# A change to a kernel

A Trainium2 kernel in Tile for eight cores. Each change is traced through the code before it is run; then its result is given, and at the end why.

## The inputs

From the reference program:

~~~python
kernel_name = 'mk_adaln_d1_jaxref_r8_efa4a6'
~~~

The reference program's inputs, by name, type and shape, before any split over the cores:

~~~text
L0_attn_x: bfloat16 [2, 1024, 256]
L0_attn_g_norm: bfloat16 [256]
L0_attn_Wq: bfloat16 [256, 2048]
L0_attn_Wkv: bfloat16 [256, 256]
L0_attn_Wout: bfloat16 [2048, 256]
L0_attn_g_out: bfloat16 [256]
L0_ffn_router_w: bfloat16 [8, 256]
L0_ffn_w1: bfloat16 [8, 352, 256]
L0_ffn_w2: bfloat16 [8, 256, 176]
L0_c: bfloat16 [2, 256]
L0_wmod: bfloat16 [256, 1536]
~~~

## The kernel

This version passes the check below.

~~~python
import concourse.tile as tile
import concourse.bass as bass
from concourse import mybir
from concourse.masks import make_identity
BF = mybir.dt.bfloat16
F16 = mybir.dt.float16
F32 = mybir.dt.float32
U32 = mybir.dt.uint32
AF = mybir.ActivationFunctionType
OP = mybir.AluOpType
AX = mybir.AxisListType
ET = mybir.EngineType
_ALL = ("core_a", "core_b", "hbm")
GROUPS = [list(range(8))]
def input_shard_spec():
    return {
        "L0_attn_x": (None, _ALL, None),
        "L0_ffn_w1": (_ALL, None, None),
        "L0_ffn_w2": (_ALL, None, None),
    }
def kernel(tc, ins, outs):
    nc = tc.nc
    from contextlib import ExitStack
    with ExitStack() as ctx:
        sb = ctx.enter_context(tc.sbuf_pool(name="sb", bufs=1))
        wk = ctx.enter_context(tc.sbuf_pool(name="wk", bufs=2))
        dram = ctx.enter_context(tc.tile_pool(name="dram", bufs=1, space=bass.MemoryType.DRAM))
        psS = ctx.enter_context(tc.psum_pool(name="psS", bufs=3))
        psO = ctx.enter_context(tc.psum_pool(name="psO", bufs=2))
        psM = ctx.enter_context(tc.psum_pool(name="psM", bufs=3))
        modd = dram.tile([4, 2, 256], F32, name="modd")
        every = [sb.tile([128, 8, 258], F16, name=f"every{b}") for b in range(2)]
        W1 = sb.tile([128, 4, 1408], BF, name="W1")
        W2d = dram.tile([8, 2, 88, 256], BF, name="W2d")
        fall = [sb.tile([128, 8, 258], BF, name="fall0")]
        fhalf = [sb.tile([64, 8, 256], BF, name=f"fhalf{i}") for i in range(2)]
        fslow = [sb.tile([128, 8, 256], BF, name=f"fslow{b}") for b in range(2)]
        cc = ctx.enter_context(tc.collective(
            replica_groups=GROUPS, sems=9,
            shared_outs=[every[0][:], every[1][:], W1[:], W2d[:], fall[0][:], *(t[:] for t in fhalf), fslow[0][:], fslow[1][:]]))
        _body(tc, nc, ins, outs[0], sb, wk, psS, psO, psM, every, W1, W2d, modd, fall, fhalf, fslow, cc)
def _body(tc, nc, ins, out, sb, wk, psS, psO, psM, every, W1, W2d, modd, fall, fhalf, fslow, cc):
    from contextlib import ExitStack
    order = ExitStack()
    order.enter_context(tc.manual_schedule(engines={ET.PE, ET.Activation, ET.DVE, ET.Pool, ET.SP}))
    x_d, wmod_d, c_d = ins["L0_attn_x"], ins["L0_wmod"], ins["L0_c"]
    V, S, G, PE = nc.vector, nc.scalar, nc.gpsimd, nc.tensor
    def pm(shape, dt=F32, name="pm"):
        return psM.tile(shape, dt, tag="pm", name=name)
    def pS(shape, dt=F32, name="s"):
        return psS.tile(shape, dt, tag="s", name=name)
    def pO(shape, dt=F32, name="o"):
        return psO.tile(shape, dt, tag="o", name=name)
    x = sb.tile([128, 2, 256], BF, name="x")
    nc.sync.dma_start(out=x[:], in_=x_d.rearrange("b p c -> p b c"))
    cT = sb.tile([128, 2, 2], BF, name="cT")
    nc.scalar.dma_start(out=cT[:], in_=c_d.rearrange("b (k p) -> p b k", p=128))
    wm0 = sb.tile([128, 2, 512], BF, name="wm0")
    wmr = wmod_d.rearrange("(k p) n -> p k n", p=128)
    for cols in (slice(256, 512), slice(0, 256)):
        nc.sync.dma_start(out=wm0[:, :, cols], in_=wmr[:, :, cols])
    gn = sb.tile([128, 2], BF, name="gn")
    nc.sync.dma_start(out=gn[:], in_=ins["L0_attn_g_norm"].rearrange("(k p) -> p k", p=128))
    wkv = sb.tile([128, 2, 256], BF, name="wkv")
    nc.sync.dma_start(out=wkv[:], in_=ins["L0_attn_Wkv"].rearrange("(k p) n -> p k n", p=128))
    wq = sb.tile([128, 2, 2048], BF, name="wq")
    wqr = ins["L0_attn_Wq"].rearrange("(k p) n -> p k n", p=128)
    for i in range(2):
        nc.sync.dma_start(out=wq[:, :, 1024 * i:1024 * i + 1024], in_=wqr[:, :, 1024 * i:1024 * i + 1024])
    w1o = sb.tile([88, 4, 256], BF, name="w1o")
    nc.sync.dma_start(out=w1o[:], in_=ins["L0_ffn_w1"][0].rearrange("(t p) c -> p t c", p=88))
    w2o = sb.tile([128, 2, 176], BF, name="w2o")
    nc.sync.dma_start(out=w2o[:], in_=ins["L0_ffn_w2"][0].rearrange("(t p) c -> p t c", p=128))
    rw8 = sb.tile([8, 256], BF, name="rw8")
    nc.sync.dma_start(out=rw8[:], in_=ins["L0_ffn_router_w"][:, :])
    go = sb.tile([128, 2], BF, name="go")
    nc.sync.dma_start(out=go[:], in_=ins["L0_attn_g_out"].rearrange("(k p) -> p k", p=128))
    dz = sb.tile([128, 512], BF, name="dz")
    V.memset(dz[:], 0.0)
    mhalf = sb.tile([128, 4], F32, name="mhalf")
    V.memset(mhalf[:], -0.5)
    send = [sb.tile([128, 258], F16, name=f"send{b}") for b in range(2)]
    for b in range(2):
        V.memset(send[b][:, 256:258], 1.0)
    warm = sb.tile([128, 1], F32, name="warm")
    S.activation(out=warm[:], in_=dz[:, 0:1], func=AF.Tanh)
    idb = sb.tile([128, 128], BF, name="idb")
    make_identity(nc, idb[:])
    idh = sb.tile([128, 128], F16, name="idh")
    V.tensor_copy(idh[:], idb[:])
    iota8 = sb.tile([128, 8], F32, name="iota8")
    G.iota(iota8[:], [[1, 8]], base=0, channel_multiplier=0, allow_small_or_imprecise_dtypes=True)
    ones = sb.tile([128, 1], BF, name="ones")
    V.memset(ones[:], 1.0)
    dps = pS([128, 512], name="dummy")
    def dummies(n, w=512):
        for _ in range(n):
            PE.matmul(dps[:, 0:w], dz[:, 0:128], dz[:, 0:w], start=True, stop=True)
    dummies(6)
    def stats(src, name):
        st = sb.tile([128, 6], F32, name="st_" + name)
        V.bn_stats(st[:], src)
        mv = sb.tile([128, 2], F32, name="mv_" + name)
        V.bn_aggr(mv[:], st[:])
        return mv
    def rsq(out_ap, src, eps):
        n = src.shape[-1]
        e = wk.tile([128, n], F32, name="rsq_e", bufs=6)
        V.tensor_scalar(e[:], src, eps, None, OP.add)
        G.tensor_tensor(out_ap, e[:], mhalf[:, 0:n], OP.pow)
    r1 = [sb.tile([128, 1], F32, name=f"r1_{b}") for b in range(2)]
    xc = [sb.tile([128, 256], F32, name=f"xc{b}") for b in range(2)]
    st0 = sb.tile([128, 6], F32, name="st_h1_0")
    V.bn_stats(st0[:], x[:, 0, :])
    th = sb.tile([128, 2, 2], F32, name="th")
    S.activation(out=th[:], in_=cT[:], func=AF.Tanh, scale=0.5)
    chc = sb.tile([128, 2, 2], F32, name="chc")
    V.tensor_scalar(chc[:], cT[:], 0.5, None, OP.mult)
    mv0 = sb.tile([128, 2], F32, name="mv_h1_0")
    V.bn_aggr(mv0[:], st0[:])
    sc = sb.tile([128, 2, 2], F16, name="sc")
    V.scalar_tensor_tensor(sc[:], th[:], 1.0, chc[:], OP.add, OP.mult)
    rsq(r1[0][:], mv0[:, 1:2], 1e-5)
    V.tensor_scalar(xc[0][:], x[:, 0, :], mv0[:, 0:1], None, OP.subtract)
    def mod_mm(dst, b, w, col):
        for k in range(2):
            PE.matmul(dst, sc[:, b, k:k + 1].to_broadcast([128, 128]), w[:, k, col:col + dst.shape[-1]],
                      start=(k == 0), stop=(k == 1))
    CA = [None, None]
    SA = [None, None]
    for b in range(2):
        al = pO if b == 0 else pS
        CA[b] = al([128, 256], name=f"ca{b}")
        mod_mm(CA[b][:], b, wm0, 256)
        SA[b] = al([128, 256], name=f"sa{b}")
        mod_mm(SA[b][:], b, wm0, 0)
    dummies(6, 256)
    xnT = [[sb.tile([128, 128], F16, name=f"xnT{b}{k}") for k in range(2)] for b in range(2)]
    epsk = [sb.tile([128, 1], F32, name=f"epsk{b}") for b in range(2)]
    epsq = [sb.tile([128, 1], F32, name=f"epsq{b}") for b in range(2)]
    r2 = [sb.tile([128, 1], F32, name=f"r2_{b}") for b in range(2)]
    z = [sb.tile([128, 256], F32, name=f"z{b}") for b in range(2)]
    hh = [sb.tile([128, 256], F32, name=f"h{b}") for b in range(2)]
    hs = [sb.tile([128, 1], F32, name=f"hs{b}") for b in range(2)]
    xn = [sb.tile([128, 256], F16, name=f"xn{b}") for b in range(2)]
    def z_op(b):
        V.scalar_tensor_tensor(z[b][:], CA[b][:], 1.0, xc[b][:], OP.add, OP.mult)
    def h_op(b):
        V.scalar_tensor_tensor(hh[b][:], z[b][:], r1[b][:], SA[b][:], OP.mult, OP.add, accum_out=hs[b][:])
    def hs_op(b):
        V.tensor_scalar(hs[b][:], hs[b][:], 1.0 / 256, None, OP.mult)
    def xn_op(b):
        V.tensor_scalar(xn[b][:], hh[b][:], hs[b][:], None, OP.subtract)
    gnf = sb.tile([128, 2], F32, name="gnf")
    def xnT_op(b):
        tp = [pm([128, 128], F16, name=f"xnT_ps{k}") for k in range(2)]
        for k in range(2):
            PE.transpose(tp[k][:], xn[b][:, k * 128:(k + 1) * 128], idh[:])
        S.activation(out=xnT[b][0][:], in_=tp[0][:], func=AF.Copy, scale=gnf[:, 0:1])
        V.tensor_scalar(xnT[b][1][:], tp[1][:], gnf[:, 1:2], None, OP.mult)
    def h_stats(b):
        h_stats2(b, stats(hh[b][:], f"h2_{b}"))
    def h_stats2(b, mv):
        rsq(r2[b][:], mv[:, 1:2], 1e-5)
        V.tensor_scalar(epsk[b][:], mv[:, 1:2], 1e-5, 6.25e-14, OP.add, OP.mult)
        V.tensor_scalar(epsq[b][:], mv[:, 1:2], 1e-5, 2.0 ** -12 * 1e-12, OP.add, OP.mult)
    KV = [None, None]
    RK = [sb.tile([128, 1], F32, name=f"rk{b}") for b in range(2)]
    ssk = [sb.tile([128, 1], F32, name=f"ssk{b}") for b in range(2)]
    kn = [sb.tile([128, 128], F16, name=f"kn{b}") for b in range(2)]
    def kv_mm(b):
        KV[b] = pm([128, 256], name="kv_ps")
        for k in range(2):
            PE.matmul(KV[b][:], xnT[b][k][:], wkv[:, k, :], start=(k == 0), stop=(k == 1))
        sqk = sb.tile([128, 128], F32, name=f"sqk{b}")
        S.activation(out=sqk[:], in_=KV[b][:, 0:128], func=AF.Square, scale=0.25, accum_out=ssk[b][:])
    def v_op(b):
        V.tensor_scalar(send[b][:, 128:256], KV[b][:, 128:256], r2[b][:], None, OP.mult)
    ok = sb.tile([128, 48], F32, name="ok")
    def k_check(b):
        V.scalar_tensor_tensor(send[b][:, 257:258], ssk[b][:], RK[b][:], RK[b][:], OP.mult, OP.mult)
    def q_check(b, j, ss, r):
        c = ok[:, 16 * b + 4 * j:16 * b + 4 * j + 4]
        G.tensor_tensor(c, ss, r, OP.mult)
        G.tensor_tensor(c, c, r, OP.mult)
    def kn_op(b):
        V.tensor_scalar(kn[b][:], KV[b][:, 0:128], RK[b][:], None, OP.mult)
    def kT_op(b):
        kt = pm([128, 128], F16, name="kT_ps")
        PE.transpose(kt[:], kn[b][:], idh[:])
        V.tensor_copy(send[b][:, 0:128], kt[:])
    def head_send(b):
        cc.remote_dma_broadcast_einops(every[b][:], send[b][:], remote_sem=cc.sems[b], repeat="R p f -> S p R f")
        cc.wait_inc(cc.sems[b], 16, acquire=[every[b][:]])
    qT = [[sb.tile([128, 4, 128], F16, name=f"qT{b}{j}") for j in range(4)] for b in range(2)]
    def q_mm(b, j, alloc):
        qp = alloc([128, 4, 128], name="q_ps")
        for k in range(2):
            PE.matmul(qp[:], xnT[b][k][:], wq[:, k, j * 512:(j + 1) * 512], start=(k == 0), stop=(k == 1))
        return qp
    def q_rest(b, j, qp):
        sq = wk.tile([128, 4, 128], F32, name="sq")
        S.activation(out=sq[:], in_=qp[:], func=AF.Square, scale=0.25)
        yield
        yield
        ss = wk.tile([128, 4], F32, name="ss", bufs=4)
        V.tensor_reduce(ss[:], sq[:], axis=AX.X, op=OP.add)
        yield
        r = wk.tile([128, 4], F32, name="rq", bufs=4)
        rsq(r[:], ss[:], epsq[b][:])
        q_check(b, j, ss[:], r[:])
        yield
        yield
        yield
        yield
        qn = wk.tile([128, 4, 128], F16, name="qn", bufs=3)
        V.tensor_tensor(qn[:], qp[:], r[:].unsqueeze(2).to_broadcast([128, 4, 128]), OP.mult)
        yield
        yield
        tp = pm([128, 4, 128], F16, name="qT_ps")
        for h in range(4):
            PE.transpose(tp[:, h, :], qn[:, h, :], idh[:])
        yield
        V.tensor_copy(qT[b][j][:], tp[:])
        yield
    def q_chunk(b, j):
        qp = q_mm(b, j, pm)
        yield
        yield from q_rest(b, j, qp)
    def run(g, n=99):
        for _ in range(n):
            if next(g, 0) == 0:
                return
    st1 = sb.tile([128, 6], F32, name="st_h1_1")
    V.bn_stats(st1[:], x[:, 1, :])
    z_op(0)
    mv1 = sb.tile([128, 2], F32, name="mv_h1_1")
    V.bn_aggr(mv1[:], st1[:])
    h_op(0)
    rsq(r1[1][:], mv1[:, 1:2], 1e-5)
    V.tensor_copy(gnf[:], gn[:])
    hs_op(0)
    V.tensor_scalar(xc[1][:], x[:, 1, :], mv1[:, 0:1], None, OP.subtract)
    xn_op(0)
    sth = sb.tile([128, 6], F32, name="st_h2_0")
    V.bn_stats(sth[:], hh[0][:])
    xnT_op(0)
    mvh = sb.tile([128, 2], F32, name="mv_h2_0")
    V.bn_aggr(mvh[:], sth[:])
    z_op(1)
    h_stats2(0, mvh)
    kv_mm(0)
    q0 = q_mm(0, 0, pO)
    ss = sb.tile([128, 4], F32, name="ss0")
    sq = sb.tile([128, 4, 128], F32, name="sq0")
    rq = sb.tile([128, 4], F32, name="rq0")
    qn = sb.tile([128, 4, 128], F16, name="qn0")
    for h in range(4):
        S.activation(out=sq[:, h, :], in_=q0[:, h, :], func=AF.Square, scale=0.25, accum_out=ss[:, h:h + 1])
    rsq(RK[0][:], ssk[0][:], epsk[0][:])
    v_op(0)
    rsq(rq[:, 0:2], ss[:, 0:2], epsq[0][:])
    kn_op(0)
    k_check(0)
    rsq(rq[:, 2:4], ss[:, 2:4], epsq[0][:])
    kT_op(0)
    head_send(0)
    q1 = q_mm(0, 1, pO)
    w1t = sb.tile([128, 2, 352], BF, name="w1t")
    w2t = sb.tile([88, 2, 256], BF, name="w2t")
    W2 = sb.tile([128, 11, 256], BF, name="W2")
    rwT = sb.tile([128, 2, 8], BF, name="rwT")
    p1 = pm([128, 2, 352], BF, name="w1_ps")
    for k in range(2):
        for t in range(4):
            PE.transpose(p1[:, k, t * 88:(t + 1) * 88], w1o[:, t, k * 128:(k + 1) * 128], idb[0:88, 0:88])
    def q0_norm(i):
        V.tensor_tensor(qn[:, 2 * i:2 * i + 2, :], q0[:, 2 * i:2 * i + 2, :],
                        rq[:, 2 * i:2 * i + 2].unsqueeze(2).to_broadcast([128, 2, 128]), OP.mult)
        qt0 = pm([128, 2, 128], F16, name="qT_ps")
        for h in range(2):
            PE.transpose(qt0[:, h, :], qn[:, 2 * i + h, :], idh[:])
        return qt0
    q1r = q_rest(0, 1, q1)
    run(q1r, 1)
    qt0 = q0_norm(0)
    S.activation(out=w1t[:], in_=p1[:], func=AF.Copy)
    p2 = pm([88, 2, 256], BF, name="w2_ps")
    for t in range(2):
        for hh_ in range(2):
            PE.transpose(p2[:, t, hh_ * 128:(hh_ + 1) * 128], w2o[:, hh_, t * 88:(t + 1) * 88], idb[:])
    V.tensor_copy(qT[0][0][:, 0:2, :], qt0[:])
    S.activation(out=w2t[:], in_=p2[:], func=AF.Copy)
    rt = pm([128, 2, 8], BF, name="rw_ps")
    for k in range(2):
        PE.transpose(rt[:, k, :], rw8[:, k * 128:(k + 1) * 128], idb[0:8, 0:8])
    S.activation(out=rwT[:], in_=rt[:], func=AF.Copy)
    qt0 = q0_norm(1)
    q_check(0, 0, ss[:], rq[:])
    V.tensor_copy(qT[0][0][:, 2:4, :], qt0[:])
    run(q1r, 3)
    h_op(1)
    run(q1r, 1)
    hs_op(1)
    xn_op(1)
    wm1 = sb.tile([128, 2, 1024], BF, name="wm1")
    V.memset(wm1[0:1, 0, 0:1], 0.0)
    nc.sync.dma_start(out=wm1[:], in_=wmr[:, :, 512:1536])
    cc.remote_dma_broadcast_einops(
        W1[:].rearrange("p a (r i) -> p a r i", r=8), w1t[:].rearrange("p k (a i) -> p (k a) i", a=2),
        remote_sem=cc.sems[2], repeat="R p a i -> S p a R i")
    cc.remote_dma_broadcast_einops(
        W2d[:], w2t[:], remote_sem=cc.sems[3], repeat="R p t h -> S R t p h")
    cc.wait_inc(cc.sems[2], 16, acquire=[W1[:]])
    def head_b():
        xnT_op(1)
        yield
        h_stats(1)
        yield
        yield
        kv_mm(1)
        yield
        yield
        rsq(RK[1][:], ssk[1][:], epsk[1][:])
        yield
        yield
        v_op(1)
        k_check(1)
        yield
        kn_op(1)
        yield
        yield
        kt = pm([128, 128], F16, name="kT_ps")
        PE.transpose(kt[:], kn[1][:], idh[:])
        yield
        yield
        V.tensor_copy(send[1][:, 0:128], kt[:])
        head_send(1)
        V.tensor_copy(wo[0:1, 0, 0:1], send[1][0:1, 0:1])
        nc.sync.dma_start(out=wo[:], in_=ins["L0_attn_Wout"].rearrange("(k p) n -> p k n", p=128))
        yield
    wo = sb.tile([128, 16, 256], BF, name="wo")
    esel = sb.tile([128, 1408], F16, name="esel")
    wpad = [sb.tile([128, 128], F16, name=f"wpad{b}") for b in range(2)]
    def esel_prep():
        for b in range(2):
            G.memset(wpad[b][:], 0.0)
        G.memset(esel[:], 1.0)
        for _ in range(8):
            yield
        G.affine_select(out=esel[:], in_=esel[:], pattern=[[1, 1408]], compare_op=OP.is_ge, fill=0.0, base=0, channel_multiplier=-176)
        for _ in range(8):
            yield
        G.affine_select(out=esel[:], in_=esel[:], pattern=[[-1, 1408]], compare_op=OP.is_ge, fill=0.0, base=175, channel_multiplier=176)
        yield
    W2g = sb.tile([128, 11, 256], F16, name="W2g")
    def w2_scale():
        for m in range(11):
            G.tensor_tensor(W2g[:, m, :], W2[:, m, :], GB[:, 1, :], OP.mult)
            yield
    MR = sb.tile([128, 4, 2, 256], F32, name="MR")
    G1, GB, SB, CB = (MR[:, v, :, :] for v in range(4))
    def mod_late():
        col = pm([128, 4, 2, 2], name="col")
        mms = [(v, k, kc) for v in range(4) for k in range(2) for kc in range(2)]
        for v, k, kc in mms:
            c0 = (0, 768, 256, 512)[v] + 128 * k
            PE.matmul(col[:, v, :, k], wm1[:, kc, c0:c0 + 128], sc[:, :, kc],
                      start=((v, k, kc) == mms[0]), stop=((v, k, kc) == mms[-1]), skip_group_check=True)
            if k == 1 and kc == 1 and v in (0, 1, 2):
                yield
        yield
        yield
        f = sb.tile([128, 4, 2, 2], F32, name="fs_f")
        u = sb.tile([128, 2, 2, 2], F32, name="fs_u")
        V.tensor_scalar(u[:], col[:, 0:2], -0.25, 0.25, OP.max, OP.min)
        s = sb.tile([128, 2, 2, 2], F32, name="fs_s")
        V.tensor_scalar(s[:], col[:, 0:2], 0.0, 0.5, OP.is_ge, OP.mult)
        V.tensor_tensor(u[:], col[:, 0:2], u[:], OP.subtract)
        V.tensor_copy(f[:, 2, :, :], col[:, 2, :, :])
        V.tensor_scalar(f[:, 3, :, :], col[:, 3, :, :], 1.0, None, OP.add)
        yield
        V.scalar_tensor_tensor(f[:, 0:2], s[:], -0.25, u[:], OP.add, OP.add)
        yield
        V.tensor_tensor(f[:, 0, :, :], f[:, 0, :, :], go[:].unsqueeze(1).to_broadcast([128, 2, 2]), OP.mult)
        yield
        hi = sb.tile([128, 16], F16, name="fs_hi")
        V.tensor_copy(hi[:], f[:].rearrange("p v b k -> p (v b k)"))
        yield
        lo = sb.tile([128, 16], F16, name="fs_lo")
        V.tensor_tensor(lo[:], f[:].rearrange("p v b k -> p (v b k)"), hi[:], OP.subtract)
        yield
        yield
        m = pm([16, 128], name="m1")
        PE.matmul(m[:], hi[:], idh[:], start=True, stop=False)
        PE.matmul(m[:], lo[:], idh[:], start=False, stop=True)
        yield
        rows = sb.tile([16, 128], F32, name="rows")
        V.tensor_copy(rows[:], m[:])
        nc.sync.dma_start(out=modd[:].rearrange("v b (k c) -> (v b k) c", k=2), in_=rows[:])
        nc.sync.dma_start(out=MR[:], in_=modd[:].unsqueeze(0).to_broadcast([128, 4, 2, 256]))
        yield
    def w2_load():
        cc.wait_inc(cc.sems[3], 16, acquire=[W2d[:]])
        nc.sync.dma_start(out=W2[:], in_=W2d[:].rearrange("r t p h -> (r t p) h").rearrange("(m q) h -> q m h", q=128))
        yield
    OT = [sb.tile([128, 16, 128], F16, name=f"OT{b}") for b in range(2)]
    Y = [None, None]
    def outproj(b, heads):
        for h in heads:
            PE.matmul(Y[b][:], OT[b][:, h, :], wo[:, h, :], start=(h == 0), stop=(h == 15))
    def group_norm(g, o, on):
        i = 2 * (g % 2)
        rl = wk.tile([128, 2, 1], F32, name="rl")
        V.reciprocal(rl[:], o[:, :, 128:129])
        V.tensor_tensor(on[:, i:i + 2, :], o[:, :, 0:128], rl[:].to_broadcast([128, 2, 128]), OP.mult)
    def group_post(b, g, o, on):
        yield
        group_norm(g, o, on)
        yield
        if g % 2 == 0 and not (b == 1 and g == 6):
            return
        hs_ = range(4) if g != 7 or b == 0 else range(2, 4)
        if b == 1 and g == 6:
            hs_ = range(2)
        yield
        tp = pm([128, len(hs_), 128], F16, name="oT_ps")
        for a, h in enumerate(hs_):
            PE.transpose(tp[:, a, :], on[:, h, :], idh[:])
        yield
        h0 = 4 * (g // 2) + hs_[0]
        V.tensor_copy(OT[b][:, h0:h0 + len(hs_), :], tp[:])
        yield
    X1 = sb.tile([128, 2, 256], F32, name="X1")
    hT = [sb.tile([128, 2, 128], F16, name=f"hT{b}") for b in range(2)]
    wT = [sb.tile([128, 128], F16, name=f"wT{b}") for b in range(2)]
    def post_ln(b):
        y = Y[b]
        mv = stats(y[:], f"o1_{b}")
        r = sb.tile([128, 1], F32, name=f"ro1_{b}")
        rsq(r[:], mv[:, 1:2], 1e-5)
        t = wk.tile([128, 256], F32, name="t_o")
        V.scalar_tensor_tensor(t[:], y[:], mv[:, 0:1], G1[:, b, :], OP.subtract, OP.mult)
        yield
        yield
        V.scalar_tensor_tensor(X1[:, b, :], t[:], r[:], x[:, b, :], OP.mult, OP.add)
        mv2 = stats(X1[:, b, :], f"o2_{b}")
        rr = sb.tile([128, 1], F32, name=f"ro2_{b}")
        rsq(rr[:], mv2[:, 1:2], 1e-5)
        t2 = wk.tile([128, 256], F32, name="t_o2")
        V.scalar_tensor_tensor(t2[:], X1[:, b, :], mv2[:, 0:1], CB[:, b, :], OP.subtract, OP.mult)
        yield
        yield
        h = wk.tile([128, 256], F16, name="h_o")
        V.scalar_tensor_tensor(h[:], t2[:], rr[:], SB[:, b, :], OP.mult, OP.add)
        yield
        yield
        tp = [pm([128, 128], F16, name=f"hT_ps{k}") for k in range(2)]
        for k in range(2):
            PE.transpose(tp[k][:], h[:, k * 128:(k + 1) * 128], idh[:])
        for k in range(2):
            S.activation(out=hT[b][:, k, :], in_=tp[k][:], func=AF.Copy)
        yield
        yield
    def router(b):
        lp = pm([128, 8], name="lg_ps")
        for k in range(2):
            PE.matmul(lp[:], hT[b][:, k, :], rwT[:, k, :], start=(k == 0), stop=(k == 1))
        yield
        m8 = wk.tile([128, 8], F32, name="m8")
        i8 = wk.tile([128, 8], U32, name="i8")
        V.max_with_indices(m8[:], i8[:], lp[:])
        d = wk.tile([128, 1], F32, name="dlt")
        V.tensor_tensor(d[:], m8[:, 0:1], m8[:, 1:2], OP.subtract)
        i8f = wk.tile([128, 2], F32, name="i8f")
        V.tensor_copy(i8f[:], i8[:, 0:2])
        tt = wk.tile([128, 1], F32, name="tt")
        S.activation(out=tt[:], in_=d[:], func=AF.Tanh, scale=0.5)
        yield
        e1 = wk.tile([128, 8], F32, name="e1")
        V.tensor_scalar(e1[:], iota8[:], i8f[:, 0:1], 0.25, OP.is_equal, OP.mult)
        e2 = wk.tile([128, 8], F32, name="e2")
        V.tensor_scalar(e2[:], iota8[:], i8f[:, 1:2], 0.25, OP.is_equal, OP.mult)
        ed = wk.tile([128, 8], F32, name="ed")
        V.tensor_tensor(ed[:], e1[:], e2[:], OP.subtract)
        es = wk.tile([128, 8], F32, name="es")
        V.tensor_tensor(es[:], e1[:], e2[:], OP.add)
        yield
        V.scalar_tensor_tensor(wpad[b][:, 0:8], ed[:], tt[:], es[:], OP.mult, OP.add)
        yield
        yield
        wp = pm([128, 128], F16, name="wT_ps")
        PE.transpose(wp[:], wpad[b][:], idh[:])
        yield
        V.tensor_copy(wT[b][:], wp[:])
        yield
    act = [sb.tile([128, 11, 128], BF, name=f"act{b}") for b in range(2)]
    wr = sb.tile([128, 11, 128], BF, name="wr")
    def moe_a():
        for m0, n in CH:
            wp = pm([128, 4, 128], name="w_ps")
            for i in range(n):
                PE.matmul(wp[:, i, :], esel[:, (m0 + i) * 128:(m0 + i + 1) * 128], wT[0][:],
                          start=(i == 0), stop=(i == n - 1), skip_group_check=True)
            for j0 in range(m0, m0 + n, 2):
                c = min(2, m0 + n - j0)
                gu = pm([128, 2, 2, 128], name="gu_ps")
                for a in range(2):
                    for i in range(c):
                        for k in range(2):
                            PE.matmul(gu[:, a, i, :], W1[:, 2 * k + a, (j0 + i) * 128:(j0 + i + 1) * 128], hT[0][:, k, :],
                                      start=(k == 0 and i == 0 and a == 0), stop=(k == 1 and i == c - 1 and a == 1),
                                      skip_group_check=True)
                yield
                if j0 == m0:
                    S.activation(out=wr[:, m0:m0 + n, :], in_=wp[:, 0:n, :], func=AF.Copy)
                t = wk.tile([128, 2, 128], F32, name="ta", bufs=3)
                S.activation(out=t[:, 0:c, :], in_=gu[:, 0, 0:c, :], func=AF.Tanh, scale=0.5)
                ub = wk.tile([128, 2, 128], BF, name="uba", bufs=3)
                S.activation(out=ub[:, 0:c, :], in_=gu[:, 1, 0:c, :], func=AF.Copy)
                yield
                s1 = wk.tile([128, 2, 128], BF, name="sa_", bufs=3)
                V.scalar_tensor_tensor(s1[:, 0:c, :], t[:, 0:c, :], 1.0, gu[:, 0, 0:c, :], OP.add, OP.mult)
                u1 = wk.tile([128, 2, 128], BF, name="ua_", bufs=3)
                G.tensor_tensor(u1[:, 0:c, :], ub[:, 0:c, :], wr[:, j0:j0 + c, :], OP.mult)
                G.tensor_tensor(act[0][:, j0:j0 + c, :], s1[:, 0:c, :], u1[:, 0:c, :], OP.mult)
    CH = [(0, 4), (4, 4), (8, 3)]
    def moe_half(b, a, m0, n, dst):
        for i in range(n):
            for k in range(2):
                PE.matmul(dst[:, i, :], W1[:, 2 * k + a, (m0 + i) * 128:(m0 + i + 1) * 128], hT[b][:, k, :],
                          start=(k == 0 and i == 0), stop=(k == 1 and i == n - 1), skip_group_check=True)
    def moe_g(b, m0, n, alloc):
        gp = alloc([128, 4, 128], name="g_ps")
        moe_half(b, 0, m0, n, gp)
        t = wk.tile([128, 4, 128], F32, name="mt", bufs=3)
        S.activation(out=t[:, 0:n, :], in_=gp[:, 0:n, :], func=AF.Tanh, scale=0.5)
        return gp, t
    def moe_u(b, m0, n, alloc):
        up = alloc([128, 4, 128], name="u_ps")
        moe_half(b, 1, m0, n, up)
        ub = wk.tile([128, 4, 128], BF, name="ub", bufs=3)
        S.activation(out=ub[:, 0:n, :], in_=up[:, 0:n, :], func=AF.Copy)
        return ub
    def moe_s(m0, n, gp, t):
        s1 = wk.tile([128, 4, 128], BF, name="s1", bufs=3)
        V.scalar_tensor_tensor(s1[:, 0:n, :], t[:, 0:n, :], 1.0, gp[:, 0:n, :], OP.add, OP.mult)
        return s1
    def moe_m(m0, n, s1, ub):
        m1 = wk.tile([128, 4, 128], BF, name="m1_", bufs=3)
        V.tensor_tensor(m1[:, 0:n, :], s1[:, 0:n, :], ub[:, 0:n, :], OP.mult)
        return m1
    def moe_w(b, m0, n, alloc):
        wp = alloc([128, 4, 128], name="w_ps")
        for i in range(n):
            PE.matmul(wp[:, i, :], esel[:, (m0 + i) * 128:(m0 + i + 1) * 128], wT[b][:],
                      start=(i == 0), stop=(i == n - 1), skip_group_check=True)
        return wp
    def down_mm(b, y2, m0, n):
        w = W2g if b else W2
        for m in range(m0, m0 + n):
            PE.matmul(y2[:], act[b][:, m, :], w[:, m, :], start=(m == 0), stop=(m == 10))
    fins = [sb.tile([128, 258], BF, name="fin0")]
    def guard():
        for b in range(2):
            V.tensor_copy(ok[:, 32 + 8 * b:40 + 8 * b], every[b][:, :, 257])
            yield
        V.tensor_scalar(ok[:], ok[:], 4.0, None, OP.is_le)
        yield
        V.memset(fins[0][:, 257:258], 0.0)
        V.tensor_reduce(fins[0][:, 256:257], ok[:], axis=AX.X, op=OP.min)
        yield
    def fin_send(b, fin, dst, sem):
        cc.remote_dma_broadcast_einops(dst[:], fin[:], remote_sem=sem, repeat="R p f -> S p R f")
        cc.wait_inc(sem, 16, acquire=[dst[:]])
        nc.sync.dma_start(out=out[b].rearrange("(r p) c -> p r c", p=128), in_=dst[:, :, 0:256])
    def fin_op(b, y2):
        if b:
            fh = sb.tile([128, 256], BF, name="finh")
            for i in range(2):
                rows = slice(64 * i, 64 * i + 64)
                V.tensor_tensor(fh[rows, :], y2[rows, :], X1[rows, b, :], OP.add)
                sem = cc.sems[5 if i == 0 else 8]
                cc.remote_dma_broadcast_einops(fhalf[i][:], fh[rows, :], remote_sem=sem, repeat="R p f -> S p R f")
                cc.wait_inc(sem, 16, acquire=[fhalf[i][:]])
            for i in range(2):
                nc.sync.dma_start(out=out[b].rearrange("(r i p) c -> i p r c", i=2, p=64)[i], in_=fhalf[i][:])
        else:
            fin = fins[b]
            t = wk.tile([128, 256], F32, name="t_f")
            V.tensor_tensor(t[:], y2[:], GB[:, b, :], OP.mult)
            V.tensor_tensor(fin[:, 0:256], t[:], X1[:, b, :], OP.add)
            fin_send(b, fin, fall[b], cc.sems[4 + b])
    steps = [(b, g, j) for b in range(2) for g in range(8) for j in range(4)]
    N = len(steps)
    P = [None] * N
    def qk(i):
        b, g, j = steps[i]
        s = pS([128, 2, 2, 128], name="s")
        for u in range(2):
            PE.matmul(s[:, u, :, :], every[b][:, 2 * j + u, 0:128], qT[b][g // 2][:, 2 * (g % 2):2 * (g % 2) + 2, :],
                      start=(u == 0), stop=(u == 1), skip_group_check=True)
        p = wk.tile([128, 2, 2, 128], BF, name="p", bufs=4)
        S.activation(out=p[:], in_=s[:], func=AF.Exp)
        P[i] = p
    def chain(*gs):
        for g in gs:
            yield from g
    def post_a():
        Y[0] = pm([128, 256], name="y_ps0")
        for q in range(2):
            outproj(0, range(8 * q, 8 * q + 8))
            yield
        yield from post_ln(0)
        yield from router(0)
        yield from moe_a()
    starts = {
        0: [q1r, q_chunk(0, 2), head_b()],
        6: [esel_prep(), q_chunk(0, 3)],
        8: [mod_late()],
        18: [w2_load()],
        14: [q_chunk(1, 0)],
        22: [q_chunk(1, 1)],
        30: [q_chunk(1, 2)],
        36: [post_a(), q_chunk(1, 3)],
        39: [w2_scale()],
        48: [guard()],
    }
    active = []
    qk(0)
    qk(1)
    o = None
    for i in range(N):
        b, g, j = steps[i]
        if i + 2 < N:
            qk(i + 2)
        if j == 0:
            o = pO([128, 2, 129], name="o")
        for u in range(2):
            for h in range(2):
                PE.matmul(o[:, h, :], P[i][:, u, h, :], every[b][:, 2 * j + u, 128:257],
                          start=(j == 0 and u == 0 and h == 0), stop=(j == 3 and u == 1 and h == 1),
                          skip_group_check=True)
        if j == 3:
            if g % 2 == 0:
                on = wk.tile([128, 4, 128], F16, name="on")
            active.insert(0, group_post(b, g, o, on))
        active += starts.get(i, [])
        for f in list(active):
            if next(f, 0) == 0:
                active.remove(f)
    dps2 = pS([128, 512], name="dummy2")
    def dummies2(n, w=512):
        for _ in range(n):
            PE.matmul(dps2[:, 0:w], dz[:, 0:128], dz[:, 0:w], start=True, stop=True)
    last, *others = active
    run(last, 2)
    Y[1] = pS([128, 256], name="y_ps1")
    outproj(1, range(9))
    run(last, 1)
    outproj(1, range(9, 14))
    run(last)
    outproj(1, range(14, 16))
    ln = post_ln(1)
    run(ln, 1)
    for f in others:
        run(f)
    y2a = pO([128, 256], name="y2_ps")
    down_mm(0, y2a, 0, 11)
    dummies2(5)
    run(ln, 5)
    fin_op(0, y2a)
    run(ln)
    rt = router(1)
    run(rt, 4)
    (a0, n0), (a1, n1), (a2, n2) = CH
    g0 = moe_g(1, a0, n0, pS)
    u0 = moe_u(1, a0, n0, pS)
    g1 = moe_g(1, a1, n1, pS)
    u1 = moe_u(1, a1, n1, pO)
    s0 = moe_s(a0, n0, *g0)
    run(rt)
    g2 = moe_g(1, a2, n2, pO)
    def w_rows(m0, n):
        wp = moe_w(1, m0, n, pm)
        wrb = wk.tile([128, 4, 128], BF, name="wrb", bufs=3)
        S.activation(out=wrb[:, 0:n, :], in_=wp[:, 0:n, :], func=AF.Copy)
        return wrb
    def act_op(m0, n, m, w):
        V.tensor_tensor(act[1][:, m0:m0 + n, :], m[:, 0:n, :], w[:, 0:n, :], OP.mult)
    w0 = w_rows(a0, n0)
    u2 = moe_u(1, a2, n2, pS)
    w1 = w_rows(a1, n1)
    w2 = w_rows(a2, n2)
    m0_ = moe_m(a0, n0, s0, u0)
    s1_ = moe_s(a1, n1, *g1)
    m1_ = moe_m(a1, n1, s1_, u1)
    act_op(a0, n0, m0_, w0)
    bad = sb.tile([128, 1], BF, name="bad")
    okr = sb.tile([128, 1], F32, name="okr")
    V.tensor_reduce(okr[:], fall[0][:, :, 256], axis=AX.X, op=OP.min)
    s2_ = moe_s(a2, n2, *g2)
    V.tensor_scalar(bad[:], okr[:], 1.0, None, OP.is_lt)
    act_op(a1, n1, m1_, w1)
    m2_ = moe_m(a2, n2, s2_, u2)
    act_op(a2, n2, m2_, w2)
    y2 = pS([128, 256], name="y2_ps")
    down_mm(1, y2, 0, 8)
    nbad = pm([1, 1], name="nbad")
    PE.matmul(nbad[:], bad[:], ones[:], start=True, stop=True)
    down_mm(1, y2, 8, 3)
    nbi = sb.tile([1, 1], mybir.dt.int32, name="nbi")
    V.tensor_copy(nbi[:], nbad[:])
    fin_op(1, y2)
    order.close()
    rv = nc.values_load(nbi[0:1, 0:1], min_val=0, max_val=128)
    def slow_attention(b):
        for h in range(16):
            sp = [pS([128, 4, 128], name="s") for _ in range(2)]
            m2 = wk.tile([128, 2], F32, name="sl_m2")
            for u in range(2):
                PE.matmul(sp[u][:], qT[b][h // 4][:, h % 4, :], every[b][:, 4 * u:4 * u + 4, 0:128], start=True, stop=True)
                V.tensor_reduce(m2[:, u:u + 1], sp[u][:], axis=AX.XY, op=OP.max)
            nm = wk.tile([128, 1], F32, name="sl_nm")
            V.tensor_tensor(nm[:], m2[:, 0:1], m2[:, 1:2], OP.max)
            V.tensor_scalar(nm[:], nm[:], -1.0, None, OP.mult)
            p = wk.tile([128, 8, 128], F16, name="sl_p")
            l2 = wk.tile([128, 2], F32, name="sl_l2")
            for u in range(2):
                S.activation(out=p[:, 4 * u:4 * u + 4, :], in_=sp[u][:], func=AF.Exp, bias=nm[:], accum_out=l2[:, u:u + 1])
            rl = wk.tile([128, 1], F32, name="sl_rl")
            V.tensor_tensor(rl[:], l2[:, 0:1], l2[:, 1:2], OP.add)
            V.reciprocal(rl[:], rl[:])
            tp = pm([128, 8, 128], F16, name="sl_pT")
            for k in range(8):
                PE.transpose(tp[:, k, :], p[:, k, :], idh[:])
            pT = wk.tile([128, 8, 128], F16, name="sl_pTs")
            V.tensor_copy(pT[:], tp[:])
            o = pO([128, 128], name="sl_o")
            for k in range(8):
                PE.matmul(o[:], pT[:, k, :], every[b][:, k, 128:256], start=(k == 0), stop=(k == 7))
            on = wk.tile([128, 128], F16, name="sl_on")
            V.tensor_scalar(on[:], o[:], rl[:], None, OP.mult)
            tp2 = pm([128, 128], F16, name="sl_oT")
            PE.transpose(tp2[:], on[:], idh[:])
            V.tensor_copy(OT[b][:, h, :], tp2[:])
    with tc.If(rv > 0):
        for b in range(2):
            slow_attention(b)
            Y[b] = pm([128, 256], name="sl_y")
            outproj(b, range(16))
            run(post_ln(b))
            run(router(b))
            for m0, n in CH:
                g = moe_g(b, m0, n, pS)
                u = moe_u(b, m0, n, pS)
                w = moe_w(b, m0, n, pO)
                ms = moe_m(m0, n, moe_s(m0, n, *g), u)
                V.tensor_tensor(act[b][:, m0:m0 + n, :], ms[:, 0:n, :], w[:, 0:n, :], OP.mult)
            y2 = pO([128, 256], name="sl_y2")
            for m in range(11):
                PE.matmul(y2[:], act[b][:, m, :], W2[:, m, :], start=(m == 0), stop=(m == 10))
            t = wk.tile([128, 256], F32, name="t_f")
            V.tensor_tensor(t[:], y2[:], GB[:, b, :], OP.mult)
            fin = sb.tile([128, 256], BF, name=f"sl_fin{b}")
            V.tensor_tensor(fin[:], t[:], X1[:, b, :], OP.add)
            fin_send(b, fin, fslow[b], cc.sems[6 + b])
~~~

## The check

Each version is built for the chip and then run in the instruction-level simulator with its race detector on. The run must end, and the outputs must be finite and agree with the reference within bounds. A version can fail by a data race, a semaphore race, a deadlock, NaN or inf, wrong values, a read of memory that it has not written, or a refusal by the build. The simulator fills memory that was never written with NaN and refuses most reads of bytes that still belong to an earlier tile. Tile gives a tile its slot at its first write; tiles of one tag take their slots in the order in which the code first writes them, while other ready work may be reordered; a deadlock over slots is found when the kernel is built.

## Change 1, to the kernel above

~~~diff
--- before.py
+++ after.py
@@ -266,6 +266,9 @@
     kT_op(0)
     head_send(0)
     q1 = q_mm(0, 1, pO)
+    wm1 = sb.tile([128, 2, 1024], BF, name="wm1")
+    V.memset(wm1[0:1, 0, 0:1], 0.0)
+    nc.sync.dma_start(out=wm1[:], in_=wmr[:, :, 512:1536])
     w1t = sb.tile([128, 2, 352], BF, name="w1t")
     w2t = sb.tile([88, 2, 256], BF, name="w2t")
     W2 = sb.tile([128, 11, 256], BF, name="W2")
@@ -298,20 +301,11 @@
     qt0 = q0_norm(1)
     q_check(0, 0, ss[:], rq[:])
     V.tensor_copy(qT[0][0][:, 2:4, :], qt0[:])
-    run(q1r, 3)
     h_op(1)
-    run(q1r, 1)
+    run(q1r, 2)
     hs_op(1)
+    run(q1r, 2)
     xn_op(1)
-    wm1 = sb.tile([128, 2, 1024], BF, name="wm1")
-    V.memset(wm1[0:1, 0, 0:1], 0.0)
-    nc.sync.dma_start(out=wm1[:], in_=wmr[:, :, 512:1536])
-    cc.remote_dma_broadcast_einops(
-        W1[:].rearrange("p a (r i) -> p a r i", r=8), w1t[:].rearrange("p k (a i) -> p (k a) i", a=2),
-        remote_sem=cc.sems[2], repeat="R p a i -> S p a R i")
-    cc.remote_dma_broadcast_einops(
-        W2d[:], w2t[:], remote_sem=cc.sems[3], repeat="R p t h -> S R t p h")
-    cc.wait_inc(cc.sems[2], 16, acquire=[W1[:]])
     def head_b():
         xnT_op(1)
         yield
@@ -399,6 +393,15 @@
         V.tensor_copy(rows[:], m[:])
         nc.sync.dma_start(out=modd[:].rearrange("v b (k c) -> (v b k) c", k=2), in_=rows[:])
         nc.sync.dma_start(out=MR[:], in_=modd[:].unsqueeze(0).to_broadcast([128, 4, 2, 256]))
+        yield
+    def expert_send():
+        cc.remote_dma_broadcast_einops(
+            W1[:].rearrange("p a (r i) -> p a r i", r=8), w1t[:].rearrange("p k (a i) -> p (k a) i", a=2),
+            remote_sem=cc.sems[2], repeat="R p a i -> S p a R i")
+        yield
+        cc.remote_dma_broadcast_einops(
+            W2d[:], w2t[:], remote_sem=cc.sems[3], repeat="R p t h -> S R t p h")
+        cc.wait_inc(cc.sems[2], 16, acquire=[W1[:]])
         yield
     def w2_load():
         cc.wait_inc(cc.sems[3], 16, acquire=[W2d[:]])
@@ -617,7 +620,8 @@
     starts = {
         0: [q1r, q_chunk(0, 2), head_b()],
         6: [esel_prep(), q_chunk(0, 3)],
-        8: [mod_late()],
+        5: [mod_late()],
+        4: [expert_send()],
         18: [w2_load()],
         14: [q_chunk(1, 0)],
         22: [q_chunk(1, 1)],
~~~

### Trace

1. The diff, hunk by hunk.
 - Hunk 1: `wm1` (SBUF bf16 [128,2,1024], pool `sb`), its one-element DVE memset and its SP load move up to just after `q1 = q_mm(0, 1, pO)`.
 - Hunk 2: `run(q1r, 3)`, `h_op(1)`, `run(q1r, 1)` become `h_op(1)`, `run(q1r, 2)`, `hs_op(1)`, `run(q1r, 2)`. The old `wm1` lines go, as do both expert broadcasts (sems 2 and 3) and the wait on `cc.sems[2]`.
 - Hunk 3: a new generator `expert_send()` carries the two broadcasts and the sem 2 wait, with a yield between the broadcasts.
 - Hunk 4: `mod_late()` starts at trip 5 instead of 8, and `expert_send()` starts at trip 4. `mod_late` holds the PSUM tile `col`, tag `pm`, pool `psM` with `bufs=3`.

2. `wm1`. The memset writes one element on DVE, and the load on SP overwrites it, so Tile orders the pair. `wmr` is built near the top and its columns 512:1536 fit the 1024 columns. The only reader is `mod_late`, much later. The tile is still allocated once under the same name, so space does not grow. Closed.

3. The `q1r` counts. Old advances before the loop: 1+3+1 = 5. New: 1+2+2 = 5. The first new pair reaches the yield after `V.tensor_reduce(ss...)`, and the second passes `rsq` and `q_check` and stops at the same fifth yield. `hs_op(1)` still follows `h_op(1)` and precedes `xn_op(1)`, and the subtraction reads the scaled `hs[1]`. Closed.

4. The expert sends. Trip 4 sends `w1t` to `W1`; trip 5 sends `w2t` to `W2d` and then waits 16 on sem 2; trip 6 ends the generator. `w1t` and `w2t` were written before the loop. Could a reader now precede the acquire? `W1` is read in `moe_a`, started from `post_a` at trip 36, and `W2d` in `w2_load` at trip 18, after its own sem 3 wait. Each semaphore still has one broadcast and one wait. `head_send(1)` comes at trip 12, so the sends still precede it in code. Each core sends `W1` before waiting for it. Closed on these lines; the engine on which `wait_inc` sits is not printed.

5. `mod_late` inputs. It reads `wm1`, `sc`, `go`, `idh`, all loaded or computed before the loop. `MR` is written earlier than before. Nothing is missing. What remains is the three `pm` slots, since `col` now lives in a different window.

6. `pm` lifetimes, counted by hand from the yields:
 - `q_chunk(0, 2)`, started at trip 0: `q_mm` writes `qp` at trip 0, `sq` at 1, `ss` at 3, `r` at 4, empty trips 5 to 7, and `qn` (DVE, last read of `qp`) at trip 8.
 - `head_b`: the two `xnT_ps` tiles at trip 0 are read at once. `kv_mm(1)` writes `KV[1]` at trip 3, `rsq` at 5, `v_op`/`k_check` at 7, `kn_op(1)` (DVE, last read) at trip 8.
 - `q1r`: after five yields, `qn` at trip 2, transposes into a `pm` tile at trip 4, copy out at trip 5.
 - `q_chunk(0, 3)`: `q_mm` writes its `qp` at trip 6, read until trip 14.
 - `col`: one yield for each of v = 0, 1, 2 (trips 5, 6, 7), v = 3 at trip 8, empty trip 9, DVE reads at trip 10. In the old code this window was 8 to 13.

7. Occupancy around the change. Trip 4: `qp` of chunk 2, `KV[1]`, `qT_ps` of `q1r`, three slots. Trip 5: `q1r` precedes `mod_late` in `active`, so its copy frees a slot and `col` takes it. After trip 5 the slots hold `qp` of chunk 2 (until 8), `KV[1]` (until 8) and `col` (until 10). At trip 6 `q_chunk(0, 3)` makes `qp = q_mm(b, j, pm)`, a fourth tile. In the old code trip 6 had just three, because `col` was not yet started.

8. Is a fourth live tile harmful in itself? Not always. In the old code at trip 10 the tiles are chunk 3's `qp`, `col`, the `oT_ps` of group 1, then chunk 2's `qT_ps`: four as well. There PE waits for the `oT_ps` copy at trip 11, which is the first DVE item there and needs only transposes PE already issued. The wait resolves. So the test is whether the releasing DVE read depends on PE work behind the blocked write.

9. That test at trip 6. All five engines are under `tc.manual_schedule(engines={ET.PE, ET.Activation, ET.DVE, ET.Pool, ET.SP})`, so each keeps code order. PE reaches the first matmul of chunk 3's `q_mm` and needs a `pm` slot. The earliest releases in code are chunk 2's `qn` and `kn_op(1)`, both on DVE at trip 8. Behind the blocked matmul on PE stand `qk(9)` and the attention matmuls of trip 7.

10. DVE order up to those releases. At trip 7, j == 3 and g == 1, so `active.insert(0, group_post(b, g, o, on))` puts the post at the front; its first advance only yields. At trip 8 it is advanced first and runs `group_norm(g, o, on)`, whose `V.reciprocal(rl[:], o[:, :, 128:129])` reads group 1's `o`. That `o` is accumulated at trips 4 to 7, with its stop at trip 7 (j == 3).

11. The cycle. The reciprocal on DVE waits for the trip 7 matmuls on PE. These stand behind chunk 3's `q_mm` on PE. That waits for a `pm` slot, released only by `qn` of chunk 2 or `kn_op(1)`. Both stand behind the reciprocal on DVE. `col` cannot help: its reads are at trip 10, later still on DVE, and its matmuls for v = 2 and v = 3 also stand behind the block on PE.

12. Could another slot be free? `psM` has three buffers, one tag, one PSUM bank each, and pools 3+2+3 fill the eight banks the Trainium skill's PSUM page gives per partition. Earlier `pm` tiles (`kv_ps` of `kv_mm(0)`, `kT_ps` of `kT_op(0)`, `w1_ps`, `w2_ps`, `rw_ps`, `qT_ps` of `q0_norm`, `xnT_ps`) have all had their last reads by trip 0. None is left to free, and none is spare.

13. Weighing. The moved load, reordered q steps and delayed sends close. Starting `mod_late` at trip 5 keeps `col` live across trip 6 and closes a PE/DVE cycle over `psM` slots, independent of timing. The forecast is a slot deadlock, met when the kernel is built. The remaining doubt is only whether the manual schedule allows any reordering past the blocked matmul.

Verdict before the run: it deadlocks (chance of passing: 5 in 100).

### Result

The version deadlocked.

~~~text
concourse.bass_interp.DeadlockException: Deadlock detected!
Tile q_ps_518 (needed by I-519, InstMatmult from kernel.py::199) is waiting for a slot of tag 'pm' of pool 'psM' (bufs=3); all of that tag's slots are held by col_497, kv_ps_452, q_ps_400.
If the tiles on a line above must be live at the same time, raise bufs= for their tag or give some of them another tag.
Core 0, ins I-520, InstMatmult from kernel.py::199 deadlocked waiting for instruction I-519, InstMatmult from kernel.py::199 to start in instruction I-520
Core 0, ins I-522, InstMatmult from kernel.py::604 deadlocked waiting for instruction I-520, InstMatmult from kernel.py::199 to start in instruction I-522
Core 0, ins I-523, InstMatmult from kernel.py::604 deadlocked waiting for instruction I-522, InstMatmult from kernel.py::604 to start in instruction I-523
Core 0, ins I-525, InstActivation from kernel.py::607 deadlocked waiting for instruction I-523, InstMatmult from kernel.py::604 to complete in instruction I-525
Core 0, ins I-525, InstActivation from kernel.py::607 deadlocked waiting for instruction I-522, InstMatmult from kernel.py::604 to complete in instruction I-525
Core 0, ins I-526, InstMatmult from kernel.py::645 deadlocked waiting for instruction I-523, InstMatmult from kernel.py::604 to start in instruction I-526
Core 0, ins I-527, InstMatmult from kernel.py::645 deadlocked waiting for instruction I-526, InstMatmult from kernel.py::645 to start in instruction I-527
Core 0, ins I-528, InstMatmult from kernel.py::645 deadlocked waiting for instruction I-526, InstMatmult from kernel.py::645 to start in instruction I-528
Core 0, ins I-529, InstMatmult from kernel.py::645 deadlocked waiting for instruction I-527, InstMatmult from concourse/kernel
~~~

## Trying a fix

Steps 7 to 11 found this cycle: `q_ps_518` is chunk 3's trip 6 tile, `q_ps_400` chunk 2's, `kv_ps_452` is `KV[1]`, and `col_497` comes from starting `mod_late` at trip 5. `col` must follow chunk 3's write; trip 7 is the earliest such start.

~~~diff
--- before.py
+++ after.py
@@ -621,5 +621,5 @@
         0: [q1r, q_chunk(0, 2), head_b()],
         6: [esel_prep(), q_chunk(0, 3)],
-        5: [mod_late()],
+        7: [mod_late()],
         4: [expert_send()],
         18: [w2_load()],
~~~

Chunk 3 takes the slot freed at trip 5. `col` then waits at trip 7, behind that trip's attention matmuls, so the reciprocal and chunk 2's `qn` at trip 8 can run and free it. Trip 10 queues as in the passing kernel; `col` is read at 12. `m1` at 18 is the third tile beside `oT_ps` and chunk (1, 0). The remaining risk is the later expert sends, whose order on the wire is unchanged. Chance of passing: 88 in 100.

The patched version passed the check.

The run confirms that a start at trip 7 builds and passes; it was not run on a chip. The patch cures the fault and gives up two of the three trips of the earlier start. In the cause, "`col` must follow chunk 3's write; trip 7 is the earliest such start" is false: listed behind `q_chunk(0, 3)` at trip 6, `col` follows that write too, yet blocks ahead of trip 7's attention matmuls.

## Why change 1 failed

The rule, from the code and the message: a slot must not be awaited on an in-order engine ahead of work that its release needs. The DVE link through the reciprocal is read from the code.

Before the change, the start at trip 8 protected these lines: chunk 3's first write had its slot, and both releasing reads of trip 8 stand ahead of `col` in the code.

On a chip. The build stops while the instructions are being ordered, so no program exists and nothing reaches a chip.

The trace in hindsight. The forecast of a deadlock was right. Steps 6, 9, 10 and 11 decided it.

Step 8 is false where it lists the old trip 10 as "four as well": `head_b` also writes `kT_ps` at trip 10, so five tiles are wanted there. That wait still resolves, through the `oT_ps` and `qT_ps` copies at trip 11.

Step 4 is false in "then waits 16 on sem 2": `cc.wait_inc` only declares the count, executes nothing by default, and holds later accesses of `W1`. The engine that the step leaves open therefore does not matter. The patched version keeps the moved load, sends and q steps and passes with them together. The doubt in step 13 about reordering past the blocked matmul is settled by the deadlock.

To carry over. When a generator's start is moved in a manually scheduled loop, recount the live tiles of each tag trip by trip, and where one too many is wanted, check whether the releasing read waits on work queued behind the blocked write.
